# A change to a kernel

A Trainium2 kernel in raw Bass for eight cores. Each change is traced through the code before it is run; then its result is given, and at the end why.

## The inputs

From the reference program:

~~~python
kernel_name = 'mk_recurrent_d1_jaxref_4096_e75b58'
~~~

The reference program's inputs, by name, type and shape, before any split over the cores:

~~~text
L0_attn_hidden_states: float32 [4, 2048, 4096]
L0_attn_in_proj_w: float32 [18560, 4096]
L0_attn_conv_w: float32 [10240, 1, 4]
L0_attn_conv_b: float32 [10240]
L0_attn_dt_bias: float32 [128]
L0_attn_A_log: float32 [128]
L0_attn_D: float32 [128]
L0_attn_norm_weight: float32 [8192]
L0_attn_out_proj_w: float32 [4096, 8192]
L0_ffn_W: float32 [4096, 4096]
L0_ffn_b: float32 [4096]
L0_ffn_A: float32 [8, 16, 4096]
L0_ffn_B: float32 [8, 4096, 16]
L0_ffn_router_W: float32 [8, 4096]
L0_ffn_router_b: float32 [8]
~~~

## The kernel

This version passes the check below. Parts that the changes do not touch are left out, as marked.

~~~python
import contextlib
import numpy as np
import ml_dtypes
import concourse.bass as bass
import concourse.mybir as mybir
from concourse.bass_utils import run_bass_kernel_spmd
F32 = mybir.dt.float32
BF16 = mybir.dt.bfloat16
AF = mybir.ActivationFunctionType
ALU = mybir.AluOpType
AX = mybir.AxisListType
HID = 4096
H = 128
G = 8
CH = 128
INTER = 8192
T = 1024
W = 1152
NCH = 8
NB = 64
EPS = 1e-5
SCALING = 2.0
QWIN = 1436.0
class Queue:
    def __init__(self, st, nc, name):
        self.name = name
        self.sem = st.enter_context(nc.semaphore("s_" + name))
        self.n = 0
        self.todo = []
        self.passed = {}
    def wait(self, *toks):
        for tok in toks:
            if tok is None:
                continue
            sem, v = tok
            if v <= 0 or self.passed.get(id(sem), 0) >= v:
                continue
            self.passed[id(sem)] = v
            self.todo.append(lambda e, s=sem, v=v: e.wait_ge(s, v))
    def op(self, fn, *toks):
        self.wait(*toks)
        self.n += 1
        self.todo.append(lambda e, f=fn, s=self.sem: f(e).then_inc(s, 1))
        return (self.sem, self.n)
    def mute(self, fn, *toks):
        self.wait(*toks)
        self.todo.append(lambda e, f=fn: f(e))
    def now(self):
        return (self.sem, self.n)
class Port:
    def __init__(self, st, nc, name):
        self.sem = st.enter_context(nc.semaphore("d_" + name))
        self.n = 0
    def go(self, q, out, in_, *toks):
        q.wait(*toks)
        self.n += 16
        q.todo.append(lambda e, o=out, i=in_, s=self.sem: e.dma_start(out=o, in_=i).then_inc(s, 16))
        return (self.sem, self.n)
    def now(self):
        return (self.sem, self.n)
def build_nc():
    nc = bass.Bass("TRN2", target_bir_lowering=False)
    def ext(name, shape, dt=F32):
        return nc.dram_tensor(name, shape, dt, kind="ExternalInput").ap()
    def scratch(name, shape, dt):
        return nc.dram_tensor(name, shape, dt, kind="Internal").ap()
    x_win = ext("x_win", [W, HID])
    x_oth = ext("x_oth", [T, HID])
    half_in = ext("half_in", [1, 1])
    xt_own = ext("xt_own", [HID, T])
    w_in_s = ext("w_in_s", [145, 128, 32 * 128])
    w_out_s = ext("w_out_s", [32, 128, 64 * 128])
    w_ffn_s = ext("w_ffn_s", [32, 128, 32 * 128])
    a_s = ext("a_s", [128, 32 * 128])
    b_flat = ext("b_flat", [128, HID])
    rwt = ext("rwt", [128, 32 * 8])
    convw = ext("convw", [128, 320])
    convb = ext("convb", [128, 80])
    dt_bias = ext("dt_bias", [128, 1])
    a_log = ext("a_log", [128, 1])
    d_col = ext("d_col", [128, 64])
    nw_col = ext("nw_col", [128, 64])
    router_b = ext("router_b", [1, 8])
# ... lines 84 to 90 left out
    outT = nc.dram_tensor("outT", [HID, T], F32, kind="ExternalOutput").ap()
# ... lines 92 to 95 left out
    scr_el = scratch("scr_el", [128, 8], F32)
    scr_y = scratch("scr_y", [NB, 128, T], BF16)
    scr_n = scratch("scr_n", [NB, 128, T], BF16)
    scr_gg = scratch("scr_gg", [32, 128, T], BF16)
    scr_rt = scratch("scr_rt", [1, 8], F32)
# ... lines 101 to 104 left out
    with st:
        SY = Queue(st, nc, "sync")
        GP = Queue(st, nc, "gpsimd")
        PE = Queue(st, nc, "tensor")
        V = Queue(st, nc, "vector")
        A = Queue(st, nc, "scalar")
        PORTS = []
        def port(name):
            p = Port(st, nc, name)
            PORTS.append(p)
            return p
        bank = [st.enter_context(nc.psum_tensor(f"bank{i}", [128, 512], F32)) for i in range(8)]
        base = 16512
        top = [base]
        def at(name, cols, dt, off):
            return nc.alloc_sbuf_tensor_at(name, [128, cols], dt, offset=off)
        def const(name, cols, dt):
            size = cols * (2 if dt == BF16 else 4)
            off = top[0]
            top[0] = off + (size + 31) // 32 * 32
            return at(name, cols, dt, off)
        ident_sb = const("ident_sb", 128, BF16)
        identf_sb = const("identf_sb", 128, F32)
# ... lines 128 to 154 left out
        XZ = base + 6400
        assert top[0] <= XZ
        WZ = XZ + 32 * W * 2
        Z = WZ + 4 * 8192
# ... lines 159 to 167 left out
        lbc = at("lbc", 2048, F32, Z + 28672)
        hbc = at("hbc", 1155, F32, Z + 36864)
        cacc = at("cacc", W, F32, Z + 41504)
        hsT = [at(f"hsT{i}", W, BF16, Z + 46112 + 2304 * i) for i in range(2)]
        gsil = [at(f"gsil{i}", T, BF16, Z + 50720 + 2048 * i) for i in range(2)]
        xdt = at("xdt", T, BF16, Z + 54816)
# ... lines 174 to 201 left out
        FZ = Z + 16384
# ... lines 203 to 239 left out
            pk.go(GP, dst[:, :], src, x_ld[1])
        pk.go(GP, half_sb[0:1, :], half_in)
        c_ld = pk.go(GP, rb_sb[0:1, :], router_b)
        V.op(lambda e: e.memset(beps[:, :], EPS))
        V.op(lambda e: e.memset(bone[:, :], 1.0))
        V.op(lambda e: e.memset(ones_sb[:, :], 1.0))
        c_v = V.op(lambda e: e.memset(zer[:, :], 0.0))
        slabs = [w_in_s[144]]
        for g in range(8):
            slabs += [w_in_s[128 + g], w_in_s[136 + g]]
        for b in range(NB):
            slabs += [w_in_s[64 + b], w_in_s[b]]
        slabs.append(a_s)
        slabs += [w_ffn_s[o] for o in range(32)]
        pw = [port(f"w{i}") for i in range(4)]
        w_ld = []
        w_free = {}
        group_free = [None, None]
        groups = [0]
        def load_slab():
            i = len(w_ld)
            if i >= len(slabs):
                return
            w_ld.append(pw[i % 4].go(GP, wr[i % 4][:, :], slabs[i], w_free.get(i - 4)))
        for _ in range(3):
            load_slab()
        done = [0]
        def product(i, c0, n, toks=(), extra=None):
            p = groups[0] % 2
            groups[0] += 1
            pb = bank[p]
            wsb = wr[i % 4]
            PE.wait(w_ld[i], group_free[p], *toks)
            for k in range(32):
                last = k == 31 and extra is None
                f = lambda e, k=k, last=last: e.matmul(
                    pb[:, 0:n], wsb[:, k * 128:(k + 1) * 128], xn[:, k * W + c0:k * W + c0 + n],
                    start=(k == 0), stop=last, skip_group_check=True)
                if last:
                    tok = PE.op(f)
                else:
                    PE.mute(f)
                if k % 8 == 7 and k != 31:
                    yield
            if extra is not None:
                tok = extra(pb)
            return p, pb, tok
        def slab(cols, take, extra=None):
            i = done[0]
            done[0] += 1
            for ci, (c0, n) in enumerate(cols):
                p, pb, tok = yield from product(
                    i, c0, n, extra=None if extra is None else lambda pb, ci=ci: extra(pb, ci))
                if ci == len(cols) - 1:
                    w_free[i] = tok
                    load_slab()
                group_free[p] = take(ci, pb, tok)
                yield
        THIRDS = [(0, 384), (384, 384), (768, 384)]
        NEAR = [(96, 352), (448, 352), (800, 352)]
        CTHIRDS = [(125, 259), (384, 384), (768, 384)]
        HALVES = [(128, 512), (640, 512)]
        xt_free = [None, None, None]
        xh_free = [None, None]
        def stats(n, xb, ld):
            i = n % 2
            V.wait(ld, c_v)
            for j in range(8):
                s = V.op(lambda e, j=j: e.bn_stats(bst[i][:, j * 6:(j + 1) * 6],
                                                   xt[xb][:, j * 512:(j + 1) * 512]))
            s = V.op(lambda e: e.bn_aggr(mv[i][:, :], bst[i][:, :]), s, norm_tok.get(n - 2))
            return A.op(lambda e: e.activation(sd[i][:, 0:1], mv[i][:, 1:2], AF.Sqrt, bias=beps[:, 0:1]), s)
        def normalize(n, xb, ld, s):
            i = n % 2
            s = V.op(lambda e: e.reciprocal(sd[i][:, 1:2], sd[i][:, 0:1]), s)
            s = V.op(lambda e: e.tensor_scalar(sd[i][:, 2:3], mv[i][:, 0:1], sd[i][:, 1:2], -1.0,
                                               ALU.mult, ALU.mult), s)
            s = A.op(lambda e: e.activation(xh[i][:, :], xt[xb][:, :], AF.Identity, bias=sd[i][:, 2:3],
                                            scale=sd[i][:, 1:2]), s, ld, xh_free[i])
            xt_free[xb] = s
            norm_tok[n] = s
            return s
        norm_tok = {}
        qn = [0]
        def q_sum(i, s, col):
            PE.wait(s, i_ld)
            for k in range(32):
                f = lambda e, k=k, first=(qn[0] == 0): e.matmul(
                    bank[7][:, k:k + 1], xh[i][:, k * 128:(k + 1) * 128], qm_sb[:, col:col + 1],
                    start=first, stop=True, skip_group_check=True)
                qn[0] += 1
                tok = PE.op(f) if k == 31 else PE.mute(f)
            return tok
        tr_tok = [None] * 4
        tr_free = [None] * 4
        def evict_tile(ti):
            for kb in range(4):
                dst = xn3[:, kb * 8:(kb + 1) * 8, ti * 128:(ti + 1) * 128]
                src = bank[2 + kb][:, :].bitcast(BF16).rearrange("p (k t) -> p k t", k=8)
                if kb % 2 == 0:
                    tr_free[kb] = V.op(lambda e, dst=dst, src=src: e.tensor_copy(dst, src), tr_tok[kb])
                else:
                    tr_free[kb] = A.op(lambda e, dst=dst, src=src: e.activation(dst, src, AF.Copy), tr_tok[kb])
        def transpose_tile(ti, s):
            i = ti % 2
            PE.wait(s, i_ld)
            for kb in range(4):
                pbf = bank[2 + kb][:, :].bitcast(BF16)
                PE.wait(tr_free[kb])
                for j in range(8):
                    k = kb * 8 + j
                    f = lambda e, j=j, k=k, pbf=pbf: e.transpose(
                        pbf[:, j * 128:(j + 1) * 128], xh[i][:, k * 128:(k + 1) * 128], ident_sb[:, :])
                    tok = PE.op(f) if j == 7 else PE.mute(f)
                tr_tok[kb] = tok
            xh_free[i] = q_sum(i, s, ti - 1) if ti > 0 else tok
        dt_ev = []
        def take_dt(ci, pb, tok):
            t = A.op(lambda e: e.activation(dtr[:, ci * 384:(ci + 1) * 384], pb[:, 0:384], AF.Identity,
                                            bias=dtb_sb[:, 0:1]), tok, c_ld)
            dt_ev.append(t)
            return t
        hb = [hbc, hbc1]
        hb_free = [None, None]
        hb_ev = {}
        def take_hbc(cols, key, u, c00=None):
            c00 = cols[0][0] if c00 is None else c00
            def take(ci, pb, tok):
                c0, n = cols[ci]
                t = A.op(lambda e: e.activation(hb[u][:, 3 + c0 - c00:3 + c0 - c00 + n], pb[:, 0:n], AF.Copy),
                         tok, hb_free[u])
                hb_ev[key] = t
                return t
            return take
        first = [(THIRDS, take_dt), (THIRDS, take_hbc(THIRDS, "B0", 0)), (CTHIRDS, take_hbc(CTHIRDS, "C0", 1))]
        later = []
        def first_piece(si, ci):
            cols, take = first[si]
            gen = product(si, *cols[ci], toks=tuple(tr_free))
            while True:
                try:
                    next(gen)
                except StopIteration as stop:
                    p, pb, tok = stop.value
                    break
            if ci == 2:
                w_free[si] = tok
            later.append((p, take, ci, pb, tok))
        def first_take():
            while later:
                p, take, ci, pb, tok = later.pop(0)
                group_free[p] = take(ci, pb, tok)
        pad = [V.op(lambda e: e.memset(hbc[:, 0:3], 0.0))]
        pad[0] = V.op(lambda e: e.memset(hbc1[:, 0:3], 0.0))
        for ti in range(9):
            xb = ti % 3
# ... lines 396 to 424 left out
        conv_free = [None]
        def conv(cf, n, dst, ev, free, u=0, sh=0):
            w = convw_sb[:, cf * 4:cf * 4 + 4]
            src = hb[u]
            s = V.op(lambda e: e.tensor_scalar(cacc[:, 0:n], src[:, sh:sh + n], w[:, 0:1], None, ALU.mult),
                     ev, conv_free[0], pad[0], c_ld)
            for k in (1, 2, 3):
                s = V.op(lambda e, k=k: e.scalar_tensor_tensor(cacc[:, 0:n], src[:, sh + k:sh + k + n],
                                                               w[:, k:k + 1], cacc[:, 0:n],
                                                               ALU.mult, ALU.add), s)
            hb_free[u] = s
            s = A.op(lambda e: e.activation(dst, cacc[:, 0:n], AF.Silu, bias=convb_sb[:, cf:cf + 1]),
                     s, *free)
            conv_free[0] = s
            return s
        bf, cf_ = hsT
        own_ln = (xt_free[0], xt_free[1], xt_free[2])
        b_tok = [conv(64, W, bf[:, :], hb_ev["B0"], ())]
        c_tok = [conv(72, T, cf_[:, 0:T], hb_ev["C0"], (), 1, 3)]
        s = V.op(lambda e: e.scalar_tensor_tensor(dtmp[:, :], dtr[:, :], -1.0, dtr[:, :], ALU.mult, ALU.min),
                 dt_ev[-1], *own_ln)
# ... lines 446 to 474 left out
        def tables(src, off, dst, neg, rdy):
            for hf in range(2):
                p = 3 + hf
                PE.wait(rdy, tb_free[hf], tr_free[hf + 1])
                for j in range(4):
                    c = hf * 4 + j
                    f = lambda e, j=j, c=c, p=p: e.transpose(
                        bank[p][:, j * 128:(j + 1) * 128], src[:, off + c * 128:off + (c + 1) * 128],
                        identf_sb[:, :])
                    tok = PE.op(f) if j == 3 else PE.mute(f)
                d_ = dst[:, hf * 512:(hf + 1) * 512]
                if neg:
                    tb_free[hf] = V.op(lambda e, d_=d_, p=p: e.tensor_scalar(d_, bank[p][:, :], -1.0, None,
                                                                             ALU.mult), tok)
                else:
                    tb_free[hf] = V.op(lambda e, d_=d_, p=p: e.tensor_copy(d_, bank[p][:, :]), tok)
            fl["dt_pe"] = tok
        def window_flag():
            tok = PE.op(lambda e: e.matmul(bank[6][0:1, 0:128], acs[:, 127:128], identf_sb[:, :], start=True,
                                           stop=True, skip_group_check=True), acs_tok, c_ld, g_free[1])
            s = V.op(lambda e: e.tensor_reduce(fl_sb[0:1, 0:1], bank[6][0:1, 0:128], axis=AX.X, op=ALU.max), tok)
            g_free[1] = s
            s = V.op(lambda e: e.tensor_scalar(fl_sb[0:1, 1:2], fl_sb[0:1, 0:1], -106.0, None, ALU.is_gt), s)
            fl["tok"] = V.op(lambda e: e.tensor_tensor(flag[0:1, :], fl_sb[0:1, 1:2], half_sb[0:1, :], ALU.mult), s)
            fl["pe"] = tok
        pBt, pGt, pCt = port("Bt"), [port("Gt0"), port("Gt1")], port("Ct")
        bc = {"b": None, "g0": None, "g1": None, "c": None, "bt": tr_free[0], "b_pe": None, "bt_pe": None}
        bc["c"] = pCt.go(SY, scr_C[0], cf_[:, 0:T], c_tok[0])
        g_free = [tr_free[3], None]
        oth = list(range(8))
        pending, loaded = [], []
        def other_load():
            ti = oth.pop(0)
            xb = ti % 2
            ld = pxt[xb].go(SY, xt[xb][:, :], x_oth[ti * 128:(ti + 1) * 128, :], xt_free[xb],
                            *((fl["dt_pe"], fl["pe"], acs_st, eh_tok, el_tok) if xb == 1 else ()))
            loaded.append((10 + ti, xb, ld))
        def other_stats():
            n, xb, ld = loaded.pop(0)
            pending.append((n, xb, ld, stats(n, xb, ld)))
        def other_norm():
            n, xb, ld, s = pending.pop(0)
            s = normalize(n, xb, ld, s)
            pending.append((n, s))
        def other_sum():
            n, s = pending.pop(0)
            xh_free[n % 2] = q_sum(n % 2, s, 8 + n - 10)
        def b_tokens(g):
            pbf = bank[2][:, :].bitcast(BF16)
            PE.wait(b_tok[0], bc["bt"])
            for j in range(8):
                f = lambda e, j=j: e.transpose(pbf[:, j * 128:(j + 1) * 128], bf[:, j * 128:(j + 1) * 128],
                                               ident_sb[:, :])
                tok = PE.op(f) if j == 7 else PE.mute(f)
            bc["bt"] = V.op(lambda e: e.tensor_copy(btst[:, :], pbf), tok, bc["b"])
            bc["b"] = pBt.go(SY, scr_B[g], btst[:, :], bc["bt"])
        def g_products(g):
            PE.wait(c_tok[0], b_tok[0])
            for hf in range(2):
                p = 5 + hf
                PE.wait(g_free[hf])
                for j in range(4):
                    c = hf * 4 + j
                    f = lambda e, c=c, j=j, p=p: e.matmul(
                        bank[p][:, j * 128:(j + 1) * 128], bf[:, 128 + c * 128:256 + c * 128],
                        cf_[:, c * 128:(c + 1) * 128], start=True, stop=True, skip_group_check=True)
                    tok = PE.op(f) if j == 3 else PE.mute(f)
                g_free[hf] = V.op(lambda e, hf=hf, p=p: e.tensor_tensor(
                    gstg[hf][:, :].rearrange("s (c l) -> s c l", c=4),
                    bank[p][:, :].rearrange("s (c l) -> s c l", c=4),
                    cmask_sb[:, :].rearrange("s (o l) -> s o l", o=1).broadcast_to((128, 4, 128)),
                    ALU.mult), tok, bc["g%d" % hf])
                bc["g%d" % hf] = pGt[hf].go(SY, scr_G[g][:, hf * 512:(hf + 1) * 512], gstg[hf][:, :], g_free[hf])
            bc["b_pe"] = tok
        side = {}
        step = [0]
        def put(at_step, fn, *args):
            side.setdefault(at_step, []).append((fn, args))
        def run(gen):
            for _ in gen:
                for fn, args in side.pop(step[0], []):
                    fn(*args)
                step[0] += 1
        put(2, b_tokens, 0)
        put(5, g_products, 0)
        put(9, tables, dtr, 128, dtT, False, dt_tok)
        put(13, tables, acs, 128, nacs, True, acs_tok)
        put(15, tables, dec, 0, decT, False, dec_tok)
        put(17, window_flag)
        for g in range(1, 8):
            s0 = 24 * (g - 1)
            put(s0 + 20, b_tokens, g)
            if g < 7:
                put(s0 + 32, g_products, g)
        other_load()
        put(6, other_stats)
        put(9, other_norm)
        put(14, other_sum)
        for j in range(7):
            put(22 + 20 * j, other_load)
            put(35 + 20 * j, other_stats)
            put(38 + 20 * j, other_norm)
            put(43 + 20 * j, other_sum)
        for g in range(1, 8):
            run(slab(THIRDS, take_hbc(THIRDS, "B%d" % g, 0)))
            b_tok[0] = conv(64 + g, W, bf[:, :], hb_ev["B%d" % g], (bc["b_pe"],))
            run(slab(CTHIRDS, take_hbc(CTHIRDS, "C%d" % g, 1)))
            c_tok[0] = conv(72 + g, T, cf_[:, 0:T], hb_ev["C%d" % g], (bc["b_pe"], bc["c"]), 1, 3)
            bc["c"] = pCt.go(SY, scr_C[g], cf_[:, 0:T], c_tok[0])
        g_products(7)
        bc_all = [bc["b"], bc["g0"], bc["g1"], bc["c"]]
        for left in sorted(side):
            for fn, args in side.pop(left):
                fn(*args)
        q_pe = PE.now()
        flag_tok = fl["tok"]
        s = V.op(lambda e: e.tensor_copy(q_sb[:, :], bank[7][:, 0:32]), q_pe)
        PE.wait(s, c_ld)
        for k in range(32):
            f = lambda e, k=k: e.matmul(bank[7][0:1, 64:72], q_sb[:, k:k + 1], rwt_sb[:, k * 8:(k + 1) * 8],
                                        start=(k == 0), stop=(k == 31), skip_group_check=True)
            tok = PE.op(f) if k == 31 else PE.mute(f)
        s = V.op(lambda e: e.scalar_tensor_tensor(rt_sb[0:1, :], bank[7][0:1, 64:72], 1.0 / QWIN, rb_sb[0:1, :],
                                                  ALU.mult, ALU.add), tok)
        s = V.op(lambda e: e.tensor_reduce(rm_sb[0:1, 0:1], rt_sb[0:1, :], axis=AX.X, op=ALU.max), s)
        s = V.op(lambda e: e.tensor_scalar(rm_sb[0:1, 0:1], rm_sb[0:1, 0:1], -1.0, None, ALU.mult), s)
        s = A.op(lambda e: e.activation(rt_sb[0:1, :], rt_sb[0:1, :], AF.Exp, bias=rm_sb[0:1, 0:1]), s)
        s = V.op(lambda e: e.reduce_sum(rm_sb[0:1, 1:2], rt_sb[0:1, :], axis=AX.X), s)
        s = V.op(lambda e: e.reciprocal(rm_sb[0:1, 2:3], rm_sb[0:1, 1:2]), s)
        s = V.op(lambda e: e.tensor_scalar(rt_sb[0:1, :], rt_sb[0:1, :], rm_sb[0:1, 2:3], SCALING,
                                           ALU.mult, ALU.mult), s)
        prt = port("rt")
        rt_st = prt.go(SY, scr_rt, rt_sb[0:1, :], s)
        for r in range(8):
            rc_ld = prt.go(SY, rc_sb[16 * r:16 * (r + 1), 0:1], scr_rt[0:1, r:r + 1].broadcast_to((16, 1)), rt_st)
        first_part = [V.now(), A.now(), PE.now(), *bc_all, eal_ld, acs_st, z_st, pxt[0].now(), pxt[1].now()]
        for q in (V, A, PE, SY):
            q.wait(*first_part)
        FS, FG, FP, FV, FA = (Queue(st, nc, "f_" + n) for n in ("sync", "gpsimd", "tensor", "vector", "scalar"))
        last = [None]
        def step_of(q, fn):
            last[0] = q.op(fn, last[0])
        def move(p, q, out, in_):
            last[0] = p.go(q, out, in_, last[0])
        def run_of(fns):
            for fn in fns[:-1]:
                FP.mute(fn, last[0])
            step_of(FP, fns[-1])
        fx, fw, fe = Port(st, nc, "f_x"), Port(st, nc, "f_w"), Port(st, nc, "f_e")
        def slab_of(w):
            move(fw, FG, wF[:, :], w)
            run_of([lambda e, k=k: e.matmul(bank[0][:, 0:259], wF[:, k * 128:(k + 1) * 128],
                                            xnF[:, k * 259:(k + 1) * 259], start=(k == 0), stop=(k == 31),
                                            skip_group_check=True) for k in range(32)])
        def conv_of(cf):
            w = convw_sb[:, cf * 4:cf * 4 + 4]
            step_of(FA, lambda e: e.activation(hbF[:, :], bank[0][:, 0:259], AF.Copy))
            step_of(FV, lambda e: e.tensor_scalar(caF[:, :], hbF[:, 0:256], w[:, 0:1], None, ALU.mult))
            for k in (1, 2, 3):
                step_of(FV, lambda e, k=k: e.scalar_tensor_tensor(caF[:, :], hbF[:, k:k + 256], w[:, k:k + 1],
                                                                  caF[:, :], ALU.mult, ALU.add))
            step_of(FA, lambda e: e.activation(ftF[:, :], caF[:, :], AF.Silu, bias=convb_sb[:, cf:cf + 1]))
            run_of([lambda e, c=c: e.transpose(bank[2][:, :].bitcast(BF16)[:, c * 128:(c + 1) * 128],
                                               ftF[:, c * 128:(c + 1) * 128], ident_sb[:, :]) for c in range(2)])
        step_of(FV, lambda e: e.memset(sF[:, :], 0.0))
        step_of(FV, lambda e: e.memset(xnF3[:, :, 256:259], 0.0))
        for ps in range(4):
# ... lines 642 to 669 left out
                move(fe, FS, pmF[:, :], pmask)
                step_of(FV, lambda e: e.tensor_tensor(dtF[:, 128:256], dtF[:, 128:256], pmF[:, :], ALU.mult))
            step_of(FV, lambda e: e.tensor_scalar(dmF[:, :], dtF[:, :], acol_sb[:, 0:1], None, ALU.mult))
            for c in range(2):
                step_of(FV, lambda e, c=c: e.tensor_tensor_scan(
                    asF[:, c * 128:(c + 1) * 128], ones_sb[:, :], dmF[:, c * 128:(c + 1) * 128], 0.0,
                    ALU.mult, ALU.add))
                step_of(FA, lambda e, c=c: e.activation(
                    deF[:, c * 128:(c + 1) * 128], asF[:, c * 128:(c + 1) * 128], AF.Exp, scale=-1.0,
                    bias=asF[:, c * 128 + 127:c * 128 + 128]))
                step_of(FA, lambda e, c=c: e.activation(elF[:, c:c + 1], asF[:, c * 128 + 127:c * 128 + 128], AF.Exp))
            step_of(FV, lambda e: e.tensor_tensor(deF[:, :], deF[:, :], dtF[:, :], ALU.mult))
            run_of([lambda e, c=c: e.transpose(bank[3][:, c * 128:(c + 1) * 128], deF[:, c * 128:(c + 1) * 128],
                                               identf_sb[:, :]) for c in range(2)])
            step_of(FV, lambda e: e.tensor_copy(dTF[:, :], bank[3][:, 0:256]))
            move(fe, FS, scr_elf, elF[:, :])
            move(fe, FS, ebF[:, :], scr_elf.rearrange("h c -> (h c)").rearrange("(o f) -> o f", o=1)
                 .broadcast_to((128, 256)))
            for g in range(8):
                slab_of(w_in_s[128 + g])
                conv_of(64 + g)
                step_of(FV, lambda e, g=g: e.tensor_copy(btF[:, g * 256:(g + 1) * 256],
                                                         bank[2][:, :].bitcast(BF16)[:, 0:256]))
            for b in range(NB):
                slab_of(w_in_s[64 + b])
                conv_of(b)
                step_of(FV, lambda e, b=b: e.tensor_tensor(
                    xdF[:, :].rearrange("s (c h p) -> s c h p", h=2, p=64),
                    bank[2][:, :].bitcast(BF16)[:, 0:256].rearrange("s (c h p) -> s c h p", h=2, p=64),
                    dTF[:, :].rearrange("s (c h o) -> s c h o", h=128, o=1)[:, :, 2 * b:2 * b + 2, :]
                    .broadcast_to((128, 2, 2, 64)), ALU.mult))
                run_of([lambda e, c=c, b=b: e.matmul(
                    bank[3][:, c * 128:(c + 1) * 128], btF[:, ((b % 8) * 2 + c) * 128:((b % 8) * 2 + c + 1) * 128],
                    xdF[:, c * 128:(c + 1) * 128], start=True, stop=True, skip_group_check=True) for c in range(2)])
                for c in range(2):
                    for h in range(2):
                        step_of(FV, lambda e, b=b, c=c, h=h: e.scalar_tensor_tensor(
                            sF[:, b * 128 + h * 64:b * 128 + h * 64 + 64], sF[:, b * 128 + h * 64:b * 128 + h * 64 + 64],
                            ebF[:, (2 * b + h) * 2 + c:(2 * b + h) * 2 + c + 1],
                            bank[3][:, c * 128 + h * 64:c * 128 + h * 64 + 64], ALU.mult, ALU.add))
        move(fe, FS, scr_eh.rearrange("o h -> (o h)").rearrange("(h o) -> h o", o=1), eh_sb[:, :])
        move(fe, FS, ehF[:, :], scr_eh.broadcast_to((128, 128)))
        step_of(FV, lambda e: e.tensor_tensor(
            sF[:, :].rearrange("n (h p) -> n h p", p=64), sF[:, :].rearrange("n (h p) -> n h p", p=64),
            ehF[:, :].rearrange("n (h o) -> n h o", o=1).broadcast_to((128, 128, 64)), ALU.mult))
        move(fe, FS, scr_n0, sF[:, :])
        for q in (FS, FG, FP, FV, FA):
            q.wait(last[0])
        def where_flagged(q, fq):
            q.wait(flag_tok)
            def body(e):
                r = e.value_load(flag[0:1, 0:1])
                with e.If(r > 0):
                    for f in fq.todo:
                        f(e)
            q.todo.append(body)
        SY.wait(eh_tok, z_st)
        for q, fq in ((SY, FS), (GP, FG), (PE, FP), (V, FV), (A, FA)):
            where_flagged(q, fq)
        pad[0] = V.op(lambda e: e.memset(hbc[:, 0:3], 0.0))
        plb = port("lbc")
        pg = [[port(f"gcb{i}{j}") for j in range(3)] for i in range(2)]
        pyg = [port("yg0"), port("yg1")]
        pnl = [port("nl0"), port("nl1")]
        pns = [port("ns0"), port("ns1")]
        pn0 = [port("n00"), port("n01")]
        hs_tok = [None] * NB
        gate_tok = [[None, None] for _ in range(NB)]
        tk = {"y_pe": [None, None], "csdo": None, "em_v": None, "hs_use": [None, None], "gate_use": [None, None],
              "xt_free": None, "st_free": [None, None], "y_free": [None, None], "stb": [None, None],
              "sq_v": None, "acc_pe": None, "yg_a": [None, None], "yg_st": {}, "norm_st": {}, "rstd": None,
              "rstd_use": None, "acc": None, "gcb_use": [None, None], "ss_free": None, "stt_a": [None, None],
              "lbc_ld": None}
        gcb_ld = {}
        def issue_gcb(b):
            i, g = b % 2, b % 8
            gcb_ld[b] = [pg[i][j].go(SY, gcb[i][j][:, :], src[g], tk["gcb_use"][i])
                         for j, src in enumerate((scr_G, scr_C, scr_B))]
            gcb_ld[b].append(pn0[i].go(SY, n0[i][:, :], scr_n0[:, b * 128:(b + 1) * 128], z_st, tk["gcb_use"][i]))
        def issue_lbc(b):
            tk["lbc_ld"] = plb.go(SY, lbc[:, :], scr_acs[2 * b:2 * b + 2, :].rearrange("h t -> (h t)")
                                  .rearrange("(o f) -> o f", o=1).broadcast_to((128, 2048)), tk["csdo"])
        def main_block(b):
            cols = THIRDS if b < 8 else NEAR
            c0 = cols[0][0]
            yield from slab(cols, take_hbc(cols, b, 0, 0))
            hs_tok[b] = conv(b, W - c0, hsT[b % 2][:, c0:W], hb_ev[b], (tk["hs_use"][b % 2],), 0, c0)
            def take_gate(ci, pb, tok):
                t = A.op(lambda e: e.activation(gsil[b % 2][:, ci * 512:(ci + 1) * 512], pb[:, :], AF.Silu),
                         tok, tk["gate_use"][b % 2])
                gate_tok[b][ci] = t
                return t
            yield from slab(HALVES, take_gate)
        def side_exp(b):
            V.wait(tk["lbc_ld"], *tk["y_pe"], *tk["stt_a"])
            for h in range(2):
                for c in range(8):
                    o = h * 1024 + c * 128
                    t = V.op(lambda e, o=o, c=c, h=h: e.tensor_scalar(
                        dd[h][:, c * 128:(c + 1) * 128], lbc[:, o:o + 128],
                        nacs[:, c * 128 + 2 * b + h:c * 128 + 2 * b + h + 1], 0.0, ALU.add, ALU.min))
                tk["e%d" % h] = A.op(lambda e, h=h: e.activation(em[:, h * 1024:(h + 1) * 1024], dd[h][:, :],
                                                                 AF.Exp), t, *tk["y_pe"])
            tk["sdo"] = A.op(lambda e: e.activation(lbc[:, :], lbc[:, :], AF.Exp), t)
        def side_x(b, part):
            i = b % 2
            pbf = bank[2][:, :].bitcast(BF16)
            lo, n = (0, 5) if part == 0 else (5, 4)
            PE.wait(hs_tok[b], tk["xt_free"])
            for j in range(n):
                f = lambda e, j=j: e.transpose(pbf[:, j * 128:(j + 1) * 128],
                                               hsT[i][:, (lo + j) * 128:(lo + j + 1) * 128], ident_sb[:, :])
                tok = PE.op(f) if j == n - 1 else PE.mute(f)
            def scaled(dst, d0, m, src0, tab):
                return lambda e: e.tensor_tensor(
                    dst[:, d0 * 128:(d0 + m) * 128].rearrange("s (c h p) -> s c h p", h=2, p=64),
                    pbf[:, src0 * 128:(src0 + m) * 128].rearrange("s (c h p) -> s c h p", h=2, p=64),
                    tab[:, :].rearrange("s (c h o) -> s c h o", h=128, o=1)[:, d0:d0 + m, 2 * b:2 * b + 2, :]
                    .broadcast_to((128, m, 2, 64)), ALU.mult)
            if part == 0:
                t1 = V.op(scaled(xdec, 0, 5, 0, decT), tok, *tk["y_pe"])
                t2_ = V.op(scaled(xdt, 0, 4, 1, dtT))
            else:
                t1 = V.op(scaled(xdec, 5, 3, 0, decT), tok)
                t2_ = V.op(scaled(xdt, 4, 4, 0, dtT))
            tk["xt_free"] = t2_
            tk["xdec%d" % part] = t1
            tk["xdt%d" % part] = t2_
        def side_states(b, part):
            i = b % 2
            PE.wait(tk["xdec1"], gcb_ld[b][2], tk["st_free"][part])
            for j in range(4):
                c = part * 4 + j
                f = lambda e, c=c, j=j: e.matmul(
                    bank[3 + part][:, j * 128:(j + 1) * 128], gcb[i][2][:, c * 128:(c + 1) * 128],
                    xdec[:, c * 128:(c + 1) * 128], start=True, stop=True, skip_group_check=True)
                tok = PE.op(f) if j == 3 else PE.mute(f)
            V.wait(tok, tk["stt_a"][part], tk["e0"])
            for j in range(4):
                k = part * 4 + j
                if k == 0:
                    tk["chain"] = V.op(lambda e: e.tensor_tensor(stt[:, 0:128], bank[3][:, 0:128],
                                                                  n0[i][:, :], ALU.add), gcb_ld[b][3])
                    continue
# ... lines 814 to 827 left out
        def side_m(b):
            i = b % 2
            for h in range(2):
                t = V.op(lambda e, h=h: e.tensor_tensor(
                    em[:, h * 1024:(h + 1) * 1024], em[:, h * 1024:(h + 1) * 1024], gcb[i][0][:, :],
                    ALU.mult), tk["e%d" % h], gcb_ld[b][0])
            tk["em_v"] = t
            tk["csdo"] = V.op(lambda e: e.tensor_tensor(
                csdo[:, :].rearrange("n (h t) -> n h t", h=2), lbc[:, :].rearrange("n (h t) -> n h t", h=2),
                gcb[i][1][:, :].rearrange("n (o t) -> n o t", o=1).broadcast_to((128, 2, 1024)), ALU.mult),
                tk["sdo"], gcb_ld[b][1], *tk["y_pe"])
        def side_y(b, part):
            pb = bank[5 + part]
            PE.wait(tk["em_v"], tk["csdo"], tk["xdt%d" % part], tk["stb"][part], tk["y_free"][part])
            for j in range(4):
# ... lines 843 to 849 left out
                for h in range(2):
# ... lines 851 to 855 left out
                    if j == 3 and h == 1:
                        tok = PE.op(f)
                    else:
                        PE.mute(f)
            tk["y_pe"][part] = tok
            if part == 1:
                tk["gcb_use"][b % 2] = tok
        def side_post(b, part):
            i = b % 2
            pb = bank[5 + part]
            s = V.op(lambda e: e.scalar_tensor_tensor(
                y1[:, :], hsT[i][:, 128 + part * 512:128 + (part + 1) * 512], d_sb[:, b:b + 1], pb[:, :],
                ALU.mult, ALU.add), tk["y_pe"][part], tk["y1_v"] if "y1_v" in tk else None)
            tk["y_free"][part] = s
            tk["hs_use"][i] = s
# ... lines 871 to 876 left out
            if b % 8 == 0:
                t = A.op(lambda e: e.activation(sl, yg[part][:, :], AF.Square), s, tk["acc_pe"])
                tk["acc%d" % part] = t
            else:
                t = A.op(lambda e: e.activation(sq[:, :], yg[part][:, :], AF.Square), s, tk["sq_v"])
                tk["sq_v"] = V.op(lambda e: e.tensor_tensor(sl, sl, sq[:, :], ALU.add), t, tk["acc%d" % part])
                tk["acc%d" % part] = tk["sq_v"]
            tk["yg_a"][part] = t
        def side_ss(part):
            pb = bank[7]
            tok = PE.op(lambda e: e.matmul(pb[:, :], ones_sb[:, :], acc[:, part * 512:(part + 1) * 512],
                                           start=True, stop=True, skip_group_check=True),
                        tk["acc%d" % part], tk["ss_free"])
            tk["acc_pe"] = tok
            sl = rstd[:, part * 512:(part + 1) * 512]
            s = A.op(lambda e: e.activation(sl, pb[:, :], AF.Ln, bias=beps[:, 0:1], scale=1.0 / 1024.0),
                     tok, tk["rstd_use"])
            tk["ss_free"] = s
            tk["rstd"] = A.op(lambda e: e.activation(sl, sl, AF.Exp, scale=-0.5), s)
        def norm_load(b):
            i = b % 2
            tk["nl%d" % i] = pnl[i].go(SY, nb[i][:, :], scr_y[b], tk["yg_st"][(b, 0)], tk["yg_st"][(b, 1)],
                                       pns[i].now())
        def side_norm(b):
            i = b % 2
            ld = tk["nl%d" % i]
            s = V.op(lambda e: e.scalar_tensor_tensor(nb[i][:, :], nb[i][:, :], nw_sb[:, b:b + 1], rstd[:, :],
                                                      ALU.mult, ALU.mult), ld, tk["rstd"])
            tk["rstd_use"] = s
            tk["norm_st"][b] = pns[i].go(SY, scr_n[b], nb[i][:, :], s)
        step[0] = 0
        SPB = 20
        for b in range(NB):
            s0 = (b + 1) * SPB
            put(s0 - 18, issue_gcb, b)
# ... lines 912 to 922 left out
        for r in range(8):
# ... lines 924 to 926 left out
            for c in range(8):
                gap = SPB if r < 7 else 4
                put(s0 + gap * c + (4 if r < 7 else 10), norm_load, 8 * r + c)
                put(s0 + gap * c + 16, side_norm, 8 * r + c)
        gate_st = {}
        pgst = [port(f"gst{i}") for i in range(4)]
        def ffn():
# ... lines 934 to 936 left out
            def take_t(ci, pb, tok):
                t = V.op(lambda e: e.tensor_scalar(t2[:, ci * 512:(ci + 1) * 512], pb[:, :], rc_sb[:, 0:1],
                                                   None, ALU.mult), tok, rc_ld, tk["gcb_use"][0])
                tt.append(t)
                return t
            yield from slab(HALVES, take_t)
            for o in range(32):
                def extra(pb, ci, o=o):
                    return PE.op(lambda e: e.matmul(pb[:, :], bfl[:, o * 128:(o + 1) * 128],
                                                    t2[:, ci * 512:(ci + 1) * 512], start=False, stop=True,
                                                    skip_group_check=True), bfl_ld, *tt)
                def take(ci, pb, tok, o=o):
                    j = (2 * o + ci) % 4
                    t = A.op(lambda e: e.activation(gst[j][:, :], pb[:, :], AF.Silu, bias=fb_sb[:, o:o + 1]),
                             tok, pgst[j].now(), tk["gcb_use"][0])
                    gate_st[(o, ci)] = pgst[j].go(A, scr_gg[o][:, ci * 512:(ci + 1) * 512], gst[j][:, :], t)
                    return t
                yield from slab(HALVES, take, extra=extra)
        for b in range(NB):
            run(main_block(b))
        started = False
        NP = 9
# ... lines 959 to 986 left out
        pob = [port("ob0"), port("ob1")]
        def nrm(k, c0, n):
            if k < NR1:
                return nr1[:, k * T + c0:k * T + c0 + n]
            if k < 63:
                return nr2[:, (k - NR1) * T + c0:(k - NR1) * T + c0 + n]
            return nr3[:, c0:c0 + n]
        bank_free = {p: ffn_done for p in range(8)}
        gl_ld, xo_ld = {}, {}
        ob_v = {}
        def fetch(o):
            i = o % 2
            gl_ld[o] = pgl[i].go(SY, gl[i][:, :], scr_gg[o], *(ob_v.get(o - 2, ffn_done)))
            xo_ld[o] = pxo[i].go(SY, ob[i][:, :], xt_own[o * 128:(o + 1) * 128, :],
                                 *(ob_v.get(o - 2, ffn_done)), pob[i].now())
        fetch(0)
        fetch(1)
        def part(o, hf, p, ks, wait):
# ... lines 1005 to 1007 left out
            for k in ks:
# ... lines 1009 to 1012 left out
                if k == 63:
                    tok = PE.op(f)
                else:
                    PE.mute(f)
            return tok
        tmp_free = [None]
        def finish_part(o, hf, p, tok):
            i = o % 2
            sl = slice(hf * 512, (hf + 1) * 512)
            s = V.op(lambda e: e.tensor_tensor(tmpo[:, :], bank[p][:, :], gl[i][:, sl], ALU.mult),
                     tok, gl_ld[o], tmp_free[0])
            bank_free[p] = [s]
            s = V.op(lambda e: e.tensor_tensor(ob[i][:, sl], ob[i][:, sl], tmpo[:, :], ALU.add), s, xo_ld[o])
            tmp_free[0] = s
            if hf == 1:
                ob_v[o] = [s]
                pob[i].go(SY, outT[o * 128:(o + 1) * 128, :], ob[i][:, :], s)
# ... lines 1030 to 1036 left out
        for o in range(32):
            for hf in range(2):
                if o < 3:
                    p = early[(o, hf)]
                    tok = part(o, hf, p, range(NR1, 64), [])
                else:
                    p = (2 * o + hf) % 8
                    tok = part(o, hf, p, range(64), bank_free[p])
# ... lines 1045 to 1049 left out
        SY.wait(*[p.now() for p in PORTS], V.now(), A.now(), PE.now())
        blk = st.enter_context(nc.Block())
        @blk.sync
        def _(eng):
            for f in SY.todo:
                f(eng)
        @blk.gpsimd
        def _(eng):
            for f in GP.todo:
                f(eng)
        @blk.tensor
        def _(eng):
            for f in PE.todo:
                f(eng)
        @blk.vector
        def _(eng):
            for f in V.todo:
                f(eng)
        @blk.scalar
        def _(eng):
            for f in A.todo:
                f(eng)
    return nc
def stage_inputs(inputs, n_cores=8):
    f32 = np.float32
    x = np.asarray(inputs["L0_attn_hidden_states"], f32)
    w_in = np.asarray(inputs["L0_attn_in_proj_w"], f32)
    conv_w = np.asarray(inputs["L0_attn_conv_w"], f32)
    conv_b = np.asarray(inputs["L0_attn_conv_b"], f32)
    dt_bias = np.asarray(inputs["L0_attn_dt_bias"], f32)
    a_log = np.asarray(inputs["L0_attn_A_log"], f32)
    D = np.asarray(inputs["L0_attn_D"], f32)
    nw = np.asarray(inputs["L0_attn_norm_weight"], f32)
    w_out = np.asarray(inputs["L0_attn_out_proj_w"], f32)
    ffn_W = np.asarray(inputs["L0_ffn_W"], f32)
    ffn_b = np.asarray(inputs["L0_ffn_b"], f32)
    ffn_A = np.asarray(inputs["L0_ffn_A"], f32)
    ffn_B = np.asarray(inputs["L0_ffn_B"], f32)
    r_W = np.asarray(inputs["L0_ffn_router_W"], f32)
    r_b = np.asarray(inputs["L0_ffn_router_b"], f32)
    b = np.arange(64)
    heads = np.stack([16 * (b // 8) + b % 8, 16 * (b // 8) + 8 + b % 8], axis=1).reshape(128)
    chans = (heads[:, None] * 64 + np.arange(64)[None, :]).reshape(INTER)
    rows = np.concatenate([chans, INTER + chans, np.arange(2 * INTER, 2 * INTER + 2048), 18432 + heads])
    crow = np.concatenate([chans, np.arange(INTER, INTER + 2048)])
    def tiles(w, nf, kt):
        return np.ascontiguousarray(
            w.T.reshape(kt, 128, nf, 128).transpose(2, 1, 0, 3).reshape(nf, 128, kt * 128))
    shared = {
        "w_in_s": tiles(w_in[rows], 145, 32),
        "w_out_s": tiles(w_out[:, chans], 32, 64),
        "w_ffn_s": tiles(ffn_W, 32, 32),
        "a_s": tiles(ffn_A.reshape(128, HID), 1, 32)[0],
        "b_flat": np.ascontiguousarray(np.transpose(ffn_B, (0, 2, 1)).reshape(128, HID)),
        "rwt": np.ascontiguousarray(r_W.T.reshape(32, 128, 8).transpose(1, 0, 2).reshape(128, 256)),
        "convw": np.ascontiguousarray(
            conv_w[crow].reshape(80, 128, 4).transpose(1, 0, 2).reshape(128, 320)),
        "convb": np.ascontiguousarray(conv_b[crow].reshape(80, 128).T),
        "dt_bias": np.ascontiguousarray(dt_bias[heads].reshape(128, 1)),
        "a_log": np.ascontiguousarray(a_log[heads].reshape(128, 1)),
        "d_col": np.ascontiguousarray(np.repeat(D[heads], 64).reshape(64, 128).T),
        "nw_col": np.ascontiguousarray(nw[chans].reshape(64, 128).T),
        "router_b": np.ascontiguousarray(r_b.reshape(1, 8)),
        "ffn_bias": np.ascontiguousarray(ffn_b.reshape(32, 128).T),
        "ident": np.eye(128, dtype=ml_dtypes.bfloat16),
        "identf": np.eye(128, dtype=f32),
        "cmask": (np.arange(128)[None, :] >= np.arange(128)[:, None]).astype(f32),
    }
    in_maps = []
    for c in range(n_cores):
        bt, half = c // 2, c % 2
        t0 = half * T
        xw = np.zeros((W, HID), f32)
        xw[128:] = x[bt, t0:t0 + T]
        hm = np.zeros((128, 128), f32)
        if half == 1:
            xw[:128] = x[bt, t0 - 128:t0]
            hm[:16, 3:] = 1.0
            hm[16:, 99:] = 1.0
        oth = (1 - half) * T
        def window(start):
            tok = start + np.arange(T)
            return ((tok >= 611) & (tok <= 2046)).astype(f32).reshape(8, 128).T
        d = dict(shared)
        d["x_win"] = xw
        d["x_oth"] = np.ascontiguousarray(x[bt, oth:oth + T])
        d["pmask"] = 1.0 - hm
        d["half_in"] = np.full((1, 1), float(half), f32)
        d["xt_own"] = np.ascontiguousarray(x[bt, t0:t0 + T].T)
        d["hmask"] = hm
        d["qmask"] = np.concatenate([window(t0), window(oth)], axis=1).astype(ml_dtypes.bfloat16)
        in_maps.append(d)
    return in_maps
def kernel(**inputs):
    in_maps = stage_inputs(inputs, 8)
    nc = build_nc()
    res = run_bass_kernel_spmd(nc, in_maps, core_ids=list(range(8)))
    o = np.zeros((4, 2048, HID), np.float32)
    for c in range(8):
        bt, half = c // 2, c % 2
        o[bt, half * T:(half + 1) * T] = res.results[c]["outT"].T
    return o
~~~

## The check

Each version is built for the chip and then run in the instruction-level simulator with its race detector on. The run must end, and the outputs must be finite and agree with the reference within bounds. A version can fail by a data race, a semaphore race, a deadlock, NaN or inf, wrong values, a read of memory that it has not written, or a refusal by the build. The simulator fills memory that was never written with NaN and refuses most reads of bytes that still belong to an earlier tile.

## Change 1, to the kernel above

~~~diff
--- before.py
+++ after.py
@@ -21,6 +21,8 @@
 EPS = 1e-5
 SCALING = 2.0
 QWIN = 1436.0
+def look_back(b):
+    return (0, 48, 64, 80, 80, 80, 80, 80)[b] if b < 8 else 104
 class Queue:
     def __init__(self, st, nc, name):
         self.name = name
@@ -296,7 +298,9 @@
                 group_free[p] = take(ci, pb, tok)
                 yield
         THIRDS = [(0, 384), (384, 384), (768, 384)]
-        NEAR = [(96, 352), (448, 352), (800, 352)]
+        def ranges(c0):
+            n = [(W - c0 + 2 - j) // 3 for j in range(3)]
+            return [(c0, n[0]), (c0 + n[0], n[1]), (c0 + n[0] + n[1], n[2])]
         CTHIRDS = [(125, 259), (384, 384), (768, 384)]
         HALVES = [(128, 512), (640, 512)]
         xt_free = [None, None, None]
@@ -576,8 +580,9 @@
             put(38 + 20 * j, other_norm)
             put(43 + 20 * j, other_sum)
         for g in range(1, 8):
-            run(slab(THIRDS, take_hbc(THIRDS, "B%d" % g, 0)))
-            b_tok[0] = conv(64 + g, W, bf[:, :], hb_ev["B%d" % g], (bc["b_pe"],))
+            c0 = look_back(g)
+            run(slab(ranges(c0), take_hbc(ranges(c0), "B%d" % g, 0, 0)))
+            b_tok[0] = conv(64 + g, W - c0, bf[:, c0:W], hb_ev["B%d" % g], (bc["b_pe"],), 0, c0)
             run(slab(CTHIRDS, take_hbc(CTHIRDS, "C%d" % g, 1)))
             c_tok[0] = conv(72 + g, T, cf_[:, 0:T], hb_ev["C%d" % g], (bc["b_pe"], bc["c"]), 1, 3)
             bc["c"] = pCt.go(SY, scr_C[g], cf_[:, 0:T], c_tok[0])
@@ -726,7 +731,10 @@
         SY.wait(eh_tok, z_st)
         for q, fq in ((SY, FS), (GP, FG), (PE, FP), (V, FV), (A, FA)):
             where_flagged(q, fq)
-        pad[0] = V.op(lambda e: e.memset(hbc[:, 0:3], 0.0))
+        for old in hsT:
+            V.op(lambda e, old=old: e.memset(old[:, 0:104], 0.0))
+        pad[0] = V.op(lambda e: e.memset(hbc[:, 0:107], 0.0))
+        hb_free[0] = pad[0]
         plb = port("lbc")
         pg = [[port(f"gcb{i}{j}") for j in range(3)] for i in range(2)]
         pyg = [port("yg0"), port("yg1")]
@@ -750,8 +758,8 @@
             tk["lbc_ld"] = plb.go(SY, lbc[:, :], scr_acs[2 * b:2 * b + 2, :].rearrange("h t -> (h t)")
                                   .rearrange("(o f) -> o f", o=1).broadcast_to((128, 2048)), tk["csdo"])
         def main_block(b):
-            cols = THIRDS if b < 8 else NEAR
-            c0 = cols[0][0]
+            c0 = look_back(b)
+            cols = ranges(c0)
             yield from slab(cols, take_hbc(cols, b, 0, 0))
             hs_tok[b] = conv(b, W - c0, hsT[b % 2][:, c0:W], hb_ev[b], (tk["hs_use"][b % 2],), 0, c0)
             def take_gate(ci, pb, tok):
@@ -1124,8 +1132,8 @@
         hm = np.zeros((128, 128), f32)
         if half == 1:
             xw[:128] = x[bt, t0 - 128:t0]
-            hm[:16, 3:] = 1.0
-            hm[16:, 99:] = 1.0
+            for blk in range(NB):
+                hm[2 * blk:2 * blk + 2, look_back(blk) + 3:] = 1.0
         oth = (1 - half) * T
         def window(start):
             tok = start + np.arange(T)
~~~

### Trace

1. The diff in order.
 - `look_back(b)`: new global, 0, 48, 64, 80 (five times) for b = 0..7, then 104.
 - `ranges(c0)` replaces `NEAR`: three column ranges over c0..1152, using product banks 0 and 1.
 - B slabs for g = 1..7: they start at c0, and the conv writes `bf[:, c0:W]` from `hbc` with shift c0.
 - Vector memsets before the main phase: both `hsT[:, 0:104]` and `hbc[:, 0:107]`; `hb_free[0] = pad[0]`.
 - `main_block`: c0 from `look_back`.
 - Host `hm`, hence `hmask` and `pmask`: rows 2b and 2b+1 open from look_back(b)+3.

2. Do the ranges tile the columns?
 - c0=0 gives 1154//3, 1153//3, 1152//3 = 384 each.
 - c0=48 gives 368 each, total 1104.
 - c0=64 gives 363, 363, 362, total 1088.
 - c0=80 gives 358, 357, 357, total 1072.
 - c0=104 gives 350, 349, 349, total 1048.
 Each is under 512 fp32, so one bank holds it. Odd starts such as 80+358+357=795 are bf16 moving operands at 2-byte alignment. The Trainium skill's SBUF page allows any multiple of the element size. PSUM output still starts at column 0.

3. Does the index arithmetic of `hbc` hold? `take_hbc(..., 0, 0)` has c00=0, so it writes `3+c0 .. 3+c0+n`; the last range ends at 3+1152=1155, the tensor's width. The conv reads `src[:, sh+k:sh+k+n]` with n=W-c0, so the end at k=3 is 1155. `cacc[:, 0:n]` fits, and the destinations `bf[:, c0:W]` and `hsT[b % 2][:, c0:W]` have n columns. Shapes agree.

4. What about the three columns c0..c0+2 that the slab did not write?
 - g=1: `hbc[:, 48:51]` holds B0 projections, because B0 used `THIRDS` and wrote 3..1154.
 - g=2: columns 64..66 come from B1, which wrote from 51.
 - g=3: columns 80..82 come from B2, which wrote from 67.
 - g=7: columns 80..82 are never rewritten after B2. Still finite.
 The first three conv outputs, tokens c0..c0+2, are wrong but finite. The mask opens at look_back+3, so they carry dt zero if the mask multiplies dt. That line is left out, but `pmF` multiplies dt in the complementary path and the former host constants 3 and 99 followed the same rule with c0 0 and 96.

5. Is B valid wherever a block needs it? Block b uses group b % 8. Block g needs B from look_back(g)+3, where the new slab is first exact. Blocks g+8, g+16 and so on need it from 107, later than 83. `bf[:, 0:c0]` keeps earlier groups' B, written first by `conv(64, W, bf[:, :], ...)`. `b_tokens` transposes it and finite values meet zero rows of `xdec`. `g_products` starts at column 128 of `bf`, always fresh.

6. Do the side steps still meet the right slab? A product yields at k=7, 15, 23 and the slab yields once, so 4 steps a range, 12 a slab and 24 a group, as before. `b_tokens(1)` is at 20, after the B1 conv queued at 12. `g_products(1)` is at 32, inside B2's slab and before its conv at 36. B7: `b_tokens` at 164, then the direct `g_products(7)`. The conv still waits on `bc["b_pe"]`, taken from matmuls that follow the transposes in the TensorE queue. The narrower write adds no reader.

7. Can the new memsets run while something reads the old contents? `bf` has PE readers, `cf_` has PE readers and the `scr_C` DMA, and `hbc` has V and A users. V executed `q.wait(*first_part)`, which holds V.now(), A.now(), PE.now() and `bc_all`, with the last C store in it. These waits precede the flagged body on V, so the old readers are finished.

8. If the flag is set, can a flagged instruction of another engine touch aliased bytes during the memsets? `for q in (FS, FG, FP, FV, FA): q.wait(last[0])` puts a wait on the last DMA in V's own body. The chain behind `last[0]` is serial, so V leaves the branch after every flagged access. If the flag is clear, no flagged access exists.

9. Are the memsets ordered before the next writers?
 - A writes `hbc[3:387]` in block 0. `hb_free[0] = pad[0]` gives that activation a wait on the last memset; without it columns 3..106 would overlap unordered.
 - `hsT[0][:, 0:W]` is written by A after waiting on a later V conv token. VectorE is strict FIFO and the V count includes the two `hsT` memsets.
 - Block 0's V read of `hbc[:, 0:3]` waits on `pad[0]` in `conv`.
 Both memset operands are bf16 or fp32 in SBUF, legal for Vector.

10. Are all columns read in the main phase written?
 - b=0 writes `hsT[0]` from 0.
 - b=1 writes `hsT[1]` from 48, and `side_x` transposes from 0: columns 0..47 come from the memset, and PE's `hs_tok[b]` is an A token behind a V token after it.
 - b=2 (from 64) and b=3 (from 80) keep older finite columns; b=8, 9 and 63 (from 104) likewise.
 - `hbc[:, 104:107]` at b=8 holds block 7's projections.
 The rewrite waits on `tk["hs_use"]` as before. The zero-dt rows of `decT` remove these values.

11. Do host rows match blocks? `heads` is stacked as [64,2] and flattened, so row 2b+h is block b, as `nacs[... 2*b+h]` also reads it. `hm[2*blk:2*blk+2, ...]` agrees. `pmask = 1.0 - hm` follows, so the full path accounts for exactly the tokens dropped.

12. Is truncation numerically safe? `window_flag` takes the maximum of `acs[:,127:128]` over heads and compares with -106. A window too short sets the flag and the slow path adds the missing state. Otherwise the dropped terms carry a factor below exp(-106). Counts are 125, 77, 61, 45 and 21 tokens. If A grows as head+1, the products for heads 0, 1, 2, 3 and 16 are 125, 154, 183, 180 and 357, so head 0 still limits. The values of A are not printed, but the runtime flag covers a different case, at the cost of time only.

13. Do names and scopes hold? `c0` in `build_nc` is new; inner functions bind their own, and the visible deferred lambdas use captured or parameter values. `THIRDS` remains for `first`. No printed use of `NEAR` is left. The `old=old` default captures each tensor.

14. Weighing: no printed line yields an unordered access, a NaN read or a lost token. The riskiest new access is the memset of `hbc[:, 0:107]` against block 0's activation write, closed by `hb_free[0] = pad[0]`. The remaining risk is a left-out line that still assumes columns 96 or 99. The forecast is that the version passes.

Verdict before the run: it passes the check (chance of passing: 88 in 100).

### Result

The version passed the check. It also gave the right result on a Trainium2 chip.

## Why change 1 passed

A near version failed with a data race:

~~~text
RaceCondition: Single-core race (core 0)
WRITE(hbc_92) without proper synchronization with prior op WRITE(hbc_92) which is DVE instruction #333, but this WRITE is only synchronized with DVE instructions through #330.
Prior Instruction I-43717 : DVE Memset out=[dt.float32@hbc_92_set:[[1155, 128], [1, 107]]] mode=Const constant=0  update:S[s_vector]++1
Current Instruction I-50801 : ACT Activation out=[dt.float32@hbc_92_set+3:[[1155, 128], [1, 384]]] in=[dt.float32@bank1_set:[[512, 128], [1, 384]], 0, 1, 0] func=ActivationFunctionType.Copy  update:S[s_scalar]++1
~~~

From that version to this one:

~~~diff
--- before.py
+++ after.py
@@ -735,4 +735,5 @@
             V.op(lambda e, old=old: e.memset(old[:, 0:104], 0.0))
         pad[0] = V.op(lambda e: e.memset(hbc[:, 0:107], 0.0))
+        hb_free[0] = pad[0]
         plb = port("lbc")
         pg = [[port(f"gcb{i}{j}") for j in range(3)] for i in range(2)]
~~~

The widened memset is the most fragile place. `pad[0] = V.op(lambda e: e.memset(hbc[:, 0:107], 0.0))` now overlaps columns 3 to 106 of the first ScalarE write of block 0, which lands at `3+c0` with c0 = 0 and 384 columns. The old memset stopped at column 2, so it was disjoint from that write, and only the convolution read needed `pad[0]`.

`take_hbc` orders its activation by the product token and `hb_free[u]`. Without `hb_free[0] = pad[0]`, that entry still holds the token of the last group's B convolution, which is older than the memsets. The near version shows the missing order. The message names the Memset with 107 columns, DVE instruction #333, against the Activation at `hbc_92_set+3` with 384 columns, ordered only through #330. The #330 is not that convolution's own token, since later Vector operations such as the C convolution and the router follow it; it matches `V.now()` in `first_part`, on which ScalarE also waits. The three memsets after that point are #331 to #333: two on `hsT` and one on `hbc`. The added line replaces the old token by that of the third.

The rule comes from the code and the message: two engines that write the same bytes need a wait that reaches the earlier write. The skill pages agree that engines are synchronized only by semaphores. The `hsT` memsets need no such line, because their next ScalarE writer waits on a later Vector token.

The trace in hindsight. Step 9 decided it: it named `hb_free[0] = pad[0]` and columns 3..106, the same pair that the near version's message reports. Recounted: the range sizes of step 2, the 4, 12 and 24 side steps of step 6, and the window counts 125, 77, 61, 45 and 21 of step 12 all hold.

Steps 4, 10 and 11 rested on left-out lines for the masked dt, and step 12 on the guess "If A grows as head+1". The passes in the simulator and on the chip settle the shorter windows for the tested inputs, but do not show the values of A or whether the flagged path ran. The near version on a chip is not run.

To carry over. When a memset on one engine is widened into columns that another engine writes next, check that the writer's own wait token covers the memset, not only the reader's.
